# A change to a kernel

A Trainium2 kernel in raw Bass. Each change is traced through the code before it is run; then its result is given, and at the end why.

## The inputs

From the reference program:

~~~python
kernel_name = 'mk_conv_attn_hybrid_d4_conv_nhwc384_r4_16881e'
~~~

The reference program's inputs, by name, type and shape:

~~~text
x: float32 [16, 16, 16, 96]
L0_conv_ln1_w: float32 [96]
L0_conv_ln1_b: float32 [96]
L0_conv_qkv_w: float32 [96, 288]
L0_conv_qkv_b: float32 [288]
L0_conv_proj_w: float32 [96, 96]
L0_conv_proj_b: float32 [96]
L0_conv_rpb_table: float32 [225, 12]
L0_conv_ln2_w: float32 [96]
L0_conv_ln2_b: float32 [96]
L0_conv_mlp_w1: float32 [96, 384]
L0_conv_mlp_b1: float32 [384]
L0_conv_mlp_w2: float32 [384, 96]
L0_conv_mlp_b2: float32 [96]
L1_conv_n1_g: float32 [96]
L1_conv_n1_b: float32 [96]
L1_conv_w_in: float32 [96, 192]
L1_conv_b_in: float32 [192]
L1_conv_k_conv: float32 [3, 3, 1, 192]
L1_conv_on_g: float32 [192]
L1_conv_on_b: float32 [192]
L1_conv_w_out: float32 [192, 96]
L1_conv_b_out: float32 [96]
L1_conv_n2_g: float32 [96]
L1_conv_n2_b: float32 [96]
L1_conv_w1: float32 [96, 384]
L1_conv_b1: float32 [384]
L1_conv_w2: float32 [384, 96]
L1_conv_b2: float32 [96]
L2_attn_Wqkv: float32 [96, 1152]
L2_attn_Wproj: float32 [384, 96]
L2_attn_bproj: float32 [96]
L2_ffn_W1: float32 [384, 96]
L2_ffn_b1: float32 [384]
L2_ffn_W2: float32 [96, 384]
L2_ffn_b2: float32 [96]
L3_attn_Wk: float32 [96, 96]
L3_attn_Wq: float32 [96, 96]
L3_attn_Wv: float32 [96, 96]
L3_attn_Wp: float32 [96, 96]
L3_attn_bp: float32 [96]
L3_ffn_gate_w: float32 [96, 4]
L3_ffn_gate_b: float32 [4]
L3_ffn_w1: float32 [4, 96, 384]
L3_ffn_b1: float32 [4, 384]
L3_ffn_w2: float32 [4, 384, 96]
L3_ffn_b2: float32 [4, 96]
~~~

## The kernel

This version passes the check below. Parts that the changes do not touch are left out, as marked.

~~~python
from contextlib import ExitStack
import numpy as np
import concourse.bass as bass
from concourse import mybir
F32 = mybir.dt.float32
BF16 = mybir.dt.bfloat16
ALU = mybir.AluOpType
ACT = mybir.ActivationFunctionType
AX = mybir.AxisListType
P = 128
IMAGES = 16
SIDE = 16
TOK = SIDE * SIDE
C = 96
# ... lines 15 to 18 left out
WS = 8
WTOK = WS * WS
H0 = 12
D0 = C // H0
# ... lines 23 to 30 left out
GT = 2 * GIMG
# ... lines 32 to 45 left out
class Core:
# ... lines 47 to 49 left out
    def sb(self, name, shape, dt=F32, ctx=None):
        return (ctx or self.ctx).enter_context(self.nc.sbuf_tensor(name, shape, dt))
    def sems(self, prefix, names):
        self.live = {n: self.nc.alloc_semaphore(name=f"{prefix}_{n}") for n in names.split()}
        return self.live
# ... lines 55 to 69 left out
def normalise(pool, k, s, n, count, y, bias, v, r, free):
# ... lines 71 to 74 left out
    after(pool, s["T"], free)
    pool.tensor_tensor(v[:, 0:count, :], var, k.eps[:, 0:count, :], ALU.add).then_inc(s["var"], 1)
    pool.tensor_tensor(y, x, mean.broadcast_to([P, count, C]), ALU.subtract).then_inc(s["centred"], 1)
# ... lines 78 to 82 left out
    pool.tensor_tensor(y, y, r[:, 0:count, :].broadcast_to([P, count, C]), ALU.mult).then_inc(s["y"], 1)
    if bias is not None:
        pool.tensor_tensor(x, x, bias[:, None, :].broadcast_to([P, count, C]), ALU.add).then_inc(s["xb"], 1)
def add_and_stats(dve, k, s, n, count, new, stats, aggr, replace=False):
    x = tiles_of(k.X, n * count, count)
    (dve.tensor_copy(x, new) if replace else dve.tensor_tensor(x, x, new, ALU.add)).then_inc(s["x"], 1)
# ... lines 89 to 92 left out
        last = dve.bn_stats(stats[:, t, :], k.X[:, bass.ds(n * count + t, 1), :])
# ... lines 94 to 97 left out
        last = dve.bn_aggr(aggr[:, t, :], stats[:, t, :])
# ... lines 99 to 101 left out
LN_SEMS = "var centred rstd y xb x bn ag mv "
def setup(k, bank, a):
    nc = k.nc
    s = k.sems("set", "x w ones bv bvwp cst bn ag mv")
    sb = k.sb
# ... lines 107 to 109 left out
    k.identb = sb("identb", [P, P], BF16)
    k.causal = sb("causal", [P, P], BF16)
    k.eps = sb("eps", [P, 8, 1])
    k.minus_half = sb("minus_half", [P, 8, 1])
    k.ones = sb("ones", [P, P])
    k.stats = sb("stats", [P, 8, 6])
    k.aggr = sb("aggr", [P, 8, 2])
    k.v, k.r = sb("ln_v", [P, 8, 1]), sb("ln_r", [P, 8, 1])
    k.Y = [sb(f"Y{i}", [P, 4, C]) for i in range(2)]
    k.hT = [sb(f"hT{i}", [C, 512]) for i in range(2)]
    loads = []
    def weight(name, shape, src, dst=None):
        t = sb(name, shape)
        loads.append((t[:] if dst is None else dst(t), src))
        return t
    def column(name, src):
        return weight(name, [src.shape[0], 1], src[:, None])
# ... lines 127 to 133 stand in the diff
    bv0_wide = sb("bv0_wide", [C, P])
    k.wp0 = weight("w_p0", [C, C], a["L0_conv_proj_w"])
    bp0 = row("w_bp0", a["L0_conv_proj_b"])
    k.bp0 = sb("bp0", [P, C])
    k.headmask = weight("headmask", [C, H0], a["headmask"])
    k.bias0 = sb("bias0", [P, WTOK, H0])
    bias0r = sb("bias0r", [P, WTOK, H0])
    table = a["L0_conv_rpb_table"]
    span = 2 * WS - 1
    for wx in range(2):
        for qy in range(WS):
            src = bass.AP(tensor=table.tensor, offset=qy * span * H0, ap=[[H0, WS], [span * H0, WS], [1, WS * H0]])
            p0 = wx * WTOK + qy * WS
            loads.append((bias0r[p0:p0 + WS].rearrange("q (y x) h -> q y (x h)", y=WS), src))
    def mlp(p, g, b, w1, b1, w2, b2):
        return dict(g=column(p + "g", g), b=column(p + "b", b), w1=weight(p + "w1", [C, HID], w1),
                    b1=weight(p + "b1", [P, KH], b1.rearrange("(k p) -> p k", p=P)),
                    w2=weight(p + "w2", [P, KH, C], w2.rearrange("(k p) c -> p k c", p=P)), b2=row(p + "b2", b2))
    stage = weight("causal_f", [P, P], a["causal"])
    loads.append((k.ident[:], a["ident"]))
    k.late = []
    first, loads = loads, k.late
# ... lines 156 to 158 left out
    k.win = weight("w_in", [C, CI], a["L1_conv_w_in"])
    k.bin = weight("b_in", [C, 2], a["L1_conv_b_in"].rearrange("(j p) -> p j", p=C))
# ... lines 161 to 163 left out
    k.ong = weight("on_g", [C, 2], a["L1_conv_on_g"].rearrange("(j p) -> p j", p=C))
    k.onb = weight("on_b", [C, 2], a["L1_conv_on_b"].rearrange("(j p) -> p j", p=C))
    k.wout = weight("w_out", [C, 2, C], a["L1_conv_w_out"].rearrange("(j p) c -> p j c", p=C))
    k.bout = row("b_out", a["L1_conv_b_out"])
    k.perm = weight("perm", [P, P], a["perm"])
    k.mixer = weight("mixer", [P, 2, TOK], a["mixer"].rearrange("(j p) t -> p j t", p=P))
# ... lines 170 to 177 left out
    k.wv2 = weight("w_v2", [C, H2 * D2], a["L2_attn_Wqkv"][:, 2 * H2 * D2:3 * H2 * D2])
# ... lines 179 to 183 left out
    k.fb1 = weight("f_b1", [P, KH], a["L2_ffn_b1"].rearrange("(k p) -> p k", p=P))
    k.fb2 = row("f_b2", a["L2_ffn_b2"])
    k.wq3 = weight("w_q3", [C, C], a["L3_attn_Wq"])
    k.wkv3 = sb("w_kv3", [C, H3, C + D3])
    for g in range(H3):
        loads.append((k.wkv3[:, g, 0:C].rearrange("c (i d) -> c i d", d=D3),
                      a["L3_attn_Wk"][:, None, g * D3:(g + 1) * D3].broadcast_to([C, H3, D3])))
    loads.append((k.wkv3[:, :, C:C + D3], a["L3_attn_Wv"].rearrange("c (g d) -> c g d", d=D3)))
    k.groupmask = weight("groupmask", [C, H3], a["groupmask"])
    k.ingroup = weight("ingroup", [C, H3], a["ingroup"])
    k.wp3 = weight("w_p3", [C, C], a["L3_attn_Wp"])
    k.bp3 = row("w_bp3", a["L3_attn_bp"])
    k.gw = weight("w_gate", [C, EXPERTS], a["L3_ffn_gate_w"])
    k.gb = row("b_gate", a["L3_ffn_gate_b"])
    k.ew1 = weight("e_w1", [C, EXPERTS, HID], a["L3_ffn_w1"].rearrange("e c h -> c e h"))
    k.eb1 = weight("e_b1", [P, EXPERTS, KH], a["L3_ffn_b1"].rearrange("e (k p) -> p e k", p=P))
    k.ew2 = weight("e_w2", [P, EXPERTS, KH, C], a["L3_ffn_w2"].rearrange("e (k p) c -> p e k c", p=P))
    k.eb2 = weight("e_b2", [P, EXPERTS, C], a["L3_ffn_b2"][None, :, :].broadcast_to([P, EXPERTS, C]))
    k.lower = weight("lower", [P, EXPERTS, EXPERTS], a["lower"][None, :, :].broadcast_to([P, EXPERTS, EXPERTS]))
    k.g76, k.g19 = HID // GROUPS, C // GROUPS
    k.f1 = weight("f_w1", [k.g76, GROUPS, C], a["L2_ffn_W1"][0:GROUPS * k.g76, :].rearrange("(g o) c -> o g c", g=GROUPS))
    k.f2 = weight("f_w2", [k.g19, GROUPS, HID], a["L2_ffn_W2"][0:GROUPS * k.g19, :].rearrange("(g o) c -> o g c", g=GROUPS))
    with nc.Block() as block:
        @block.sync
        def _(sp):
            for wx in range(2):
                for r in range(WS):
                    p0 = wx * WTOK + r * WS
                    src = a["x"].rearrange("b (y i) (v c) d -> v i c (b y) d", i=WS, c=WS)[wx, r]
                    sp.dma_start(k.X[p0:p0 + WS, :, :], src).then_inc(s["x"], 16)
            sp.wait_ge(s["x"], 16 * 2 * WS)
        @block.gpsimd
# ... lines 216 to 221 stand in the diff
            pool.wait_ge(s["w"], 16 * len(first))
            pool.wait_ge(s["ones"], 1)
            pool.tensor_scalar(bv0_wide[:], k.ones[0:C, :], bv0[:], 0.0, ALU.mult, ALU.add).then_inc(s["bv"], 1)
            pool.tensor_copy(k.identb[:], k.ident[:])
            pool.tensor_copy(k.bias0[:], bias0r[:, ::-1, :])
            pool.tensor_copy(k.causal[:], stage[:]).then_inc(s["cst"], 1)
        @block.tensor
        def _(pe):
            pe.wait_ge(s["w"], 16 * len(first))
            pe.wait_ge(s["bv"], 1)
            pe.matmul(bank[0][:, 0:C], bv0_wide[:], k.wp0[:], start=True, stop=True).then_inc(s["bvwp"], 1)
        @block.scalar
        def _(act):
            for dst, src in first:
                act.dma_start(dst, src, allow_slow_non_contiguous=True).then_inc(s["w"], 16)
            act.wait_ge(s["w"], 16 * len(first))
        @block.vector
        def _(dve):
            dve.wait_ge(s["x"], 16 * 2 * WS)
            for n in range(TILES // 4):
                for t in range(4):
                    last = dve.bn_stats(k.stats[:, t, :], k.X[:, bass.ds(n * 4 + t, 1), :])
                last.then_inc(s["bn"], 1)
                after(dve, s["bn"], n + 1)
                for t in range(4):
                    last = dve.bn_aggr(k.aggr[:, t, :], k.stats[:, t, :])
                last.then_inc(s["ag"], 1)
                after(dve, s["ag"], n + 1)
                dve.tensor_copy(tiles_of(k.MV, n * 4, 4), k.aggr[:, 0:4, :]).then_inc(s["mv"], 1)
                after(dve, s["mv"], n + 1)
            dve.wait_ge(s["bvwp"], 1)
            dve.tensor_tensor(k.bp0[:], bank[0][:, 0:C], bp0[:], ALU.add).then_inc(s["cst"], 1)
def window_attention(k, bank):
    nc = k.nc
    s = k.sems("wa", LN_SEMS + "late init bq T hT qk q kx vp v sc add mx sub exp pt pte av rec a oT oTe pj")
    with ExitStack() as ctx:
# ... lines 258 to 266 stand in the diff
        mx = [sb(f"mx{i}", [P, H0, 1]) for i in range(2)]
        PT = sb("pt", [P, 2, 3, P])
        rec = sb("rec", [P, H0 // 2, 2, 1])
        A = [sb(f"a{i}", [P, 2, C]) for i in range(2)]
        AT = sb("at", [C, TOK])
        scale = float(D0) ** -0.5
        with nc.Block() as block:
            @block.sync
            def _(sp):
                for dst, src in k.late:
                    sp.dma_start(dst, src, allow_slow_non_contiguous=True).then_inc(s["late"], 16)
                sp.wait_ge(s["late"], 16 * len(k.late))
            @block.gpsimd
            def _(pool):
                for i in range(2):
                    pool.memset(vb[i][:], 0.0).then_inc(s["bq"], 1)
                pool.wait_ge(s["bq"], 2)
                for i in range(2):
                    pool.memset(vb[i][0:WTOK, :, :, 2 * D0:2 * D0 + 1], 1.0).then_inc(s["init"], 1)
                    pool.wait_ge(s["init"], i + 1)
# ... lines 287 to 293 stand in the diff
                norm(1, 1)
                def body(n, slot, first, last):
                    for t in range(2):
                        after(pool, s["mx"], 2 * n + t + 1)
                        pool.tensor_tensor(S[t][:], S[t][:], mx[t][:].broadcast_to([P, H0, WTOK]), ALU.subtract).then_inc(s["sub"], 1)
                        if t == 0 and exists(n + 2, IMAGES):
                            norm(n + 2, slot)
                pipeline(pool, IMAGES, body)
            @block.tensor
            def _(pe):
                def tokens_t(n, slot):
                    after(pe, s["y"], n + 1)
                    after(pe, s["hT"], n)
                    after(pe, s["oTe"], n - 2)
                    for t in range(2):
                        last = pe.transpose(bank[0][0:C, t * P:(t + 1) * P], k.Y[slot][:, t, :], k.ident[:])
                    last.then_inc(s["T"], 1)
                def queries_keys(n, slot):
                    after(pe, s["hT"], n + 1)
                    after(pe, s["q"], n)
                    after(pe, s["kx"], 2 * n)
                    h = h2[slot][:, :, 0, :]
                    pe.matmul(bank[1][0:C, 0:TOK], k.wqkv0[:, 0:C], h, start=True, stop=True)
                    pe.matmul(bank[1][0:C, TOK:2 * TOK], k.wqkv0[:, C:2 * C], h, start=True, stop=True).then_inc(s["qk"], 1)
                def values(n, slot):
                    after(pe, s["v"], n)
                    for w in range(4):
                        last = pe.matmul(bank[2][:, w * C:(w + 1) * C], h2[slot][:, w, :, :].rearrange("p i k -> p (i k)"), k.wqkv0[:, 2 * C:3 * C], start=True, stop=True)
                    last.then_inc(s["vp"], 1)
                def scores(n, t, slot):
                    after(pe, s["add"], 2 * n + t)
                    for half in range(2):
                        for w in range(2):
                            o = (2 * t + w) * WTOK
                            last = pe.matmul(bank[3 + half][w * WTOK:(w + 1) * WTOK, 0:384], qT[slot][:, o:o + WTOK],
                                             kx[slot][:, half * 6:half * 6 + 6, o:o + WTOK], start=True, stop=True)
                    last.then_inc(s["sc"], 1)
                def probs_t(n, t):
                    after(pe, s["exp"], 2 * n + t + 1)
                    after(pe, s["pte"], 2 * n + t)
                    for j in range(H0 // 2):
                        last = pe.transpose(bank[5 + j // 3][:, (j % 3) * P:(j % 3 + 1) * P],
                                            E[t][:, 2 * j:2 * j + 2, :].rearrange("p h k -> p (h k)"), k.ident[:])
                    last.then_inc(s["pt"], 1)
                def attend(n, t, slot):
                    after(pe, s["pte"], 2 * n + t + 1)
                    after(pe, s["a"], 2 * n + t)
                    after(pe, s["v"], n + 1)
                    if t == 0:
                        after(pe, s["x"], n)
                    for j in range(H0 // 2):
                        for w in range(2):
                            last = pe.matmul(bank[7][w * WTOK:(w + 1) * WTOK, j * 18:(j + 1) * 18],
                                             PT[:, j // 3, j % 3, w * WTOK:(w + 1) * WTOK], vb[slot][:, 2 * t + w, j, :],
                                             start=True, stop=True)
                    last.then_inc(s["av"], 1)
                def outputs_t(n, slot, tokens):
                    after(pe, s["a"], 2 * n + 2)
                    after(pe, s["hT"], tokens)
                    for t in range(2):
                        last = pe.transpose(bank[0][0:C, t * P:(t + 1) * P], A[slot][:, t, :], k.ident[:])
                    last.then_inc(s["oT"], 1)
                def project(n):
                    after(pe, s["oTe"], n + 1)
                    for t in range(2):
                        last = pe.matmul(bank[7][:, t * C:(t + 1) * C], AT[:, t * P:(t + 1) * P], k.wp0[:], start=True, stop=True)
                    last.then_inc(s["pj"], 1)
                tokens_t(0, 0)
                queries_keys(0, 0)
                values(0, 0)
                def body(n, slot, first, last):
                    after(pe, s["kx"], 2 * n + 2)
                    after(pe, s["q"], n + 1)
                    scores(n, 0, slot)
                    if not last:
                        tokens_t(n + 1, 1 - slot)
                    if not first:
                        probs_t(n - 1, 1)
                    if not last:
                        queries_keys(n + 1, 1 - slot)
                    if not first:
                        attend(n - 1, 1, 1 - slot)
                        outputs_t(n - 1, 1 - slot, n + 1 if last else n + 2)
                    scores(n, 1, slot)
                    if not first:
                        project(n - 1)
                    probs_t(n, 0)
                    if not last:
                        values(n + 1, 1 - slot)
                    attend(n, 0, slot)
                pipeline(pe, IMAGES, body)
                probs_t(IMAGES - 1, 1)
                attend(IMAGES - 1, 1, 1)
                outputs_t(IMAGES - 1, 1, IMAGES)
# ... lines 388 to 394 stand in the diff
                    for b in range(2):
                        last = act.activation(PT[:, b, :, :], bank[5 + b][:, 0:384].rearrange("p (j q) -> p j q", j=3), ACT.Copy)
                    last.then_inc(s["pte"], 1)
                def exps(n, t):
                    after(act, s["sub"], 2 * n + t + 1)
                    after(act, s["pt"], 2 * n + t - 1)
                    act.activation(E[t][:], S[t][:], ACT.Exp).then_inc(s["exp"], 1)
                def out_t(n):
                    after(act, s["oT"], n + 1)
                    after(act, s["pj"], n)
                    act.activation(AT[:], bank[0][0:C, 0:TOK], ACT.Copy).then_inc(s["oTe"], 1)
# ... lines 406 to 417 stand in the diff
                    for half in range(2):
                        rows = slice(half * WTOK, (half + 1) * WTOK)
                        src = bank[2][rows, 0:4 * C].rearrange("p (v j i d) -> p v j i d", v=4, i=2, d=D0)
                        last = act.activation(vb[slot][rows, :, :, half * D0:(half + 1) * D0], src[:, :, :, half, :], ACT.Copy)
                    last.then_inc(s["v"], 1)
                tokens(0, 0)
                queries(0, 0)
                values(0, 0)
                def body(n, slot, first, last):
                    if not last:
                        tokens(n + 1, 1 - slot)
                    if not first:
                        pt_out(n - 1, 1)
                    if not last:
                        queries(n + 1, 1 - slot)
                    exps(n, 0)
                    if not first:
# ... lines 435 to 443 left out
            def _(dve):
                def heads_out(n, t, slot):
                    after(dve, s["av"], 2 * n + t + 1)
                    after(dve, s["oT"], n - 1)
                    o = bank[7][:, 0:108].rearrange("p (j c) -> p j c", c=18)
                    dve.reciprocal(rec[:], o[:, :, 16:18, None]).then_inc(s["rec"], 1)
                    after(dve, s["rec"], 2 * n + t + 1)
                    dve.tensor_tensor(A[slot][:, t, :].rearrange("p (j i d) -> p j i d", j=H0 // 2, i=2),
                                      o[:, :, 0:16].rearrange("p j (i d) -> p j i d", i=2),
                                      rec[:].broadcast_to([P, H0 // 2, 2, D0]), ALU.mult).then_inc(s["a"], 1)
                def residual(n):
                    after(dve, s["pj"], n + 1)
                    after(dve, s["xb"], n + 1)
                    add_and_stats(dve, k, s, n, 2, bank[7][:, 0:2 * C].rearrange("p (t c) -> p t c", t=2), k.stats, k.aggr)
                def keys_by_head(n, slot, part):
                    if part == 0:
                        after(dve, s["qk"], n + 1)
# ... lines 461 to 467 stand in the diff
                    after(dve, s["sc"], 2 * n + t + 1)
                    after(dve, s["exp"], 2 * n + t - 1)
                    for half in range(2):
                        hs = slice(half * 6, half * 6 + 6)
                        last = dve.tensor_tensor(S[t][:, hs, :], bank[3 + half][:, 0:384].rearrange("p (h k) -> p h k", h=6),
                                                 k.bias0[:, :, hs].rearrange("p k h -> p h k"), ALU.add)
# ... lines 474 to 479 stand in the diff
                    biased_scores(n, 0)
                    if not first:
                        heads_out(n - 1, 1, 1 - slot)
                    if not last:
                        keys_by_head(n + 1, 1 - slot, 0)
                    if not first:
                        residual(n - 1)
                    if not last:
                        keys_by_head(n + 1, 1 - slot, 1)
                    biased_scores(n, 1)
                    heads_out(n, 0, slot)
                pipeline(dve, IMAGES, body)
                heads_out(IMAGES - 1, 1, 1)
                residual(IMAGES - 1)
def mlp(k, bank, prefix, w):
    nc = k.nc
    s = k.sems(prefix, LN_SEMS + "T hT up gelu down")
    steps = TILES // 4
    with ExitStack() as ctx:
        G = [k.sb(f"{prefix}_G{i}", [P, KH, 512], F32, ctx) for i in range(2)]
        with nc.Block() as block:
# ... lines 501 to 506 left out
            def _(pe):
# ... lines 508 to 515 left out
                def body(n, slot, first):
                    after(pe, s["y"], n + 1)
                    after(pe, s["hT"], n)
                    for t in range(4):
                        last = pe.transpose(bank[6][0:C, t * P:(t + 1) * P], k.Y[slot][:, t, :], k.ident[:])
                    last.then_inc(s["T"], 1)
                    if not first:
                        down(n - 1, 1 - slot)
                    after(pe, s["hT"], n + 1)
                    after(pe, s["gelu"], KH * (n - 1))
                    for j in range(KH):
                        pe.matmul(bank[3 * slot + j][:], w["w1"][:, j * P:(j + 1) * P], k.hT[slot][:], start=True, stop=True).then_inc(s["up"], 1)
# ... lines 528 to 530 left out
            def _(act):
                def body(n, slot, first):
                    after(act, s["down"], n - 1)
                    for j in range(KH):
                        after(act, s["up"], KH * n + j + 1)
                        act.activation(G[slot][:, j, :], bank[3 * slot + j][:], ACT.Gelu, bias=w["b1"][:, j:j + 1]).then_inc(s["gelu"], 1)
                pairs(act, steps, body)
            @block.vector
            def _(dve):
# ... lines 540 to 543 left out
                def body(n, slot, first):
                    after(dve, s["T"], n + 1)
                    after(dve, s["up"], KH * (n - 1))
                    dve.tensor_scalar(k.hT[slot][:], bank[6][0:C, :], w["g"][:], w["b"][:], ALU.mult, ALU.add).then_inc(s["hT"], 1)
# ... lines 548 to 553 left out
def conv_mixer(k, bank):
    nc = k.nc
    s = k.sems("cm", LN_SEMS + "z T hT in p taps acc1 conv ct loc mix bn2 ag2 va2 rs2 z2 zT zTe out diag init")
    with ExitStack() as ctx:
        def sb(name, shape, dt=F32):
            return k.sb("cm_" + name, shape, dt, ctx)
# ... lines 560 to 568 left out
        with nc.Block() as block:
            @block.gpsimd
            def _(pool):
                for i in range(2):
                    last = pool.memset(grid[i][:], 0.0)
                last.then_inc(s["init"], 1)
                for tap in range(9):
                    last = pool.tensor_scalar(diag[:, tap, :], k.ident[0:C, 0:C], k.kconv[:, 1, tap:tap + 1], 0.0, ALU.mult, ALU.add)
                last.then_inc(s["diag"], 1)
                def rstd2(n):
                    after(pool, s["ag2"], n + 1)
                    after(pool, s["z2"], n)
                    pool.tensor_tensor(v2[:], ag2[:, :, 1:2], k.eps[:, 0:2, :], ALU.add).then_inc(s["va2"], 1)
# ... lines 582 to 594 left out
            def _(pe):
# ... lines 596 to 620 left out
                def tokens(n, slot):
                    after(pe, s["y"], n + 1)
                    after(pe, s["hT"], n)
                    for t in range(2):
                        last = pe.transpose(bank[0][0:C, t * P:(t + 1) * P], k.Y[slot][:, t, :], k.ident[:])
                    last.then_inc(s["T"], 1)
                def widen(n, slot):
                    after(pe, s["hT"], n + 1)
                    after(pe, s["p"], n)
                    for j in range(2):
                        last = pe.matmul(bank[1][0:C, j * TOK:(j + 1) * TOK], k.win[:, j * C:(j + 1) * C], k.hT[slot][:, 0:TOK], start=True, stop=True)
# ... lines 632 to 669 left out
            def _(act):
                act.wait_ge(s["init"], 1)
                def zt(n):
                    after(act, s["zT"], n + 1)
                    after(act, s["out"], n)
                    for j in range(2):
                        last = act.activation(ZT[:, j, :, :], bank[5][0:C, j * 2 * P:(j + 1) * 2 * P].rearrange("p (t q) -> p t q", t=2),
                                              ACT.Identity, bias=k.onb[:, j:j + 1], scale=k.ong[:, j:j + 1])
                    last.then_inc(s["zTe"], 1)
                def tokens(n, slot):
                    after(act, s["T"], n + 1)
                    after(act, s["in"], n - 1)
                    for y in range(2):
                        last = act.activation(raster(k.hT[slot][:, 0:TOK], y), bank[0][0:C, y * P:(y + 1) * P].rearrange("p (v i c) -> p v i c", v=2, i=WS),
                                              ACT.Identity, bias=k.b3[:], scale=k.g3[:])
                    last.then_inc(s["hT"], 1)
                def widened(n, slot):
# ... lines 687 to 689 left out
                    for j in range(2):
                        last = act.activation(grid[slot][:, j, 1:1 + SIDE, 1:1 + SIDE],
                                              bank[1][0:C, j * TOK:(j + 1) * TOK].rearrange("p (i c) -> p i c", c=SIDE),
                                              ACT.Identity, bias=k.bin[:, j:j + 1])
# ... lines 694 to 712 left out
            def _(dve):
# ... lines 714 to 734 left out
                def body(n, slot, first, last):
# ... lines 736 to 738 left out
                    for tap in range(9):
# ... lines 740 to 748 left out
                        else:
                            after(dve, s["conv"], 9 * n + tap)
                            dve.scalar_tensor_tensor(out=o, in0=src, scalar=kk, in1=o, op0=ALU.mult, op1=ALU.add).then_inc(s["conv"], 1)
# ... lines 752 to 757 left out
def full_attention(k, bank):
    nc = k.nc
    s = k.sems("fa", LN_SEMS + "init T hT pj e1 e2 sc nm exp rec nrm pt pte av ote out")
    with ExitStack() as ctx:
        def sb(name, shape, dt=F32):
            return k.sb("fa_" + name, shape, dt, ctx)
        qT = [sb(f"q{i}", [P, PAIRS2, TOK]) for i in range(2)]
# ... lines 765 to 770 left out
        PT = [sb(f"pt{i}", [P, 2, TOK]) for i in range(4)]
        OT = [sb(f"ot{i}", [P, PAIRS2, TOK]) for i in range(2)]
        scale = float(D2) ** -0.5
        U = H2
        with nc.Block() as block:
            @block.gpsimd
            def _(pool):
                for t in kz + V:
                    last = pool.memset(t[:], 0.0)
                last.then_inc(s["init"], 1)
# ... lines 781 to 784 left out
            def _(pe):
                def score(n, h, slot):
                    u = U * n + h
                    after(pe, s["exp"], u - 1)
                    for c in range(2):
                        last = pe.matmul(bank[3 + h % 2][:, c * TOK:(c + 1) * TOK], qT[slot][:, h // 2, c * P:(c + 1) * P],
                                         kz[slot][:, h, :], start=True, stop=True)
                    last.then_inc(s["sc"], 1)
                def probs(n, h):
                    u = U * n + h
                    after(pe, s["nrm"], u + 1)
                    after(pe, s["pte"], u - 1)
# ... lines 797 to 800 left out
                    last.then_inc(s["pt"], 1)
                def values(n, p, slot):
                    after(pe, s["pte"], U * n + 2 * p + 2)
# ... lines 804 to 808 left out
                    last.then_inc(s["av"], 1)
# ... lines 810 to 816 left out
                def tokens(m, slot):
# ... lines 818 to 821 left out
                    last.then_inc(s["T"], 1)
                def project(m, j, slot):
                    if j == 0:
                        after(pe, s["hT"], m + 1)
                    b = bank[1 + j % 2]
                    after(pe, s["e1"] if j % 2 == 0 else s["e2"], 3 * m + j // 2)
                    if j < 4:
                        for i in range(2):
                            w = (k.wq2 if j < 2 else k.wk2)[:, 2 * (j % 2) + i, :, :].rearrange("c h d -> c (h d)")
                            last = pe.matmul(b[:, i * TOK:(i + 1) * TOK], w, k.hT[slot][:, 0:TOK], start=True, stop=True)
                    else:
                        last = pe.matmul(b[:, 0:H2 * D2], k.hT[slot][:, (j - 4) * P:(j - 3) * P], k.wv2[:], start=True, stop=True)
                    last.then_inc(s["pj"], 1)
# ... lines 835 to 871 left out
            def _(act):
                def exps(n, h):
                    u = U * n + h
                    after(act, s["nm"], u + 1)
                    after(act, s["pt"], u - 1)
                    after(act, s["rec"], u - 1)
                    for c in range(2):
                        last = act.activation(E[h % 2][:, c, :], bank[3 + h % 2][:, c * TOK:(c + 1) * TOK], ACT.Exp,
                                              bias=nm[h % 2][:, c:c + 1], accum_out=sm[h % 2][:, c:c + 1])
                    last.then_inc(s["exp"], 1)
                def pt_out(n, h):
                    after(act, s["pt"], U * n + h + 1)
                    after(act, s["av"], PAIRS2 * n + h // 2 - 1)
                    act.activation(PT[h % 4][:], bank[5 + h % 2][:].rearrange("p (a b) -> p a b", a=2), ACT.Copy).then_inc(s["pte"], 1)
                def tokens(m, slot):
                    after(act, s["T"], m + 1)
                    after(act, s["pj"], 6 * (m - 1))
                    act.activation(k.hT[slot][:, 0:TOK], bank[0][0:C, 0:TOK], ACT.Copy).then_inc(s["hT"], 1)
                def project(m, j, slot):
                    after(act, s["pj"], 6 * m + 2 * j + 1)
                    if j == 0:
                        after(act, s["sc"], U * (m - 1))
                        act.activation(qT[slot][:, 0:2, :], bank[1][:].rearrange("p (a b) -> p a b", a=2), ACT.Copy, scale=scale).then_inc(s["e1"], 1)
# ... lines 895 to 899 left out
                    else:
                        after(act, s["av"], PAIRS2 * (m - 1))
                        act.activation(V[slot][:, 0, :, 0:D2], bank[1][:, 0:H2 * D2].rearrange("p (h d) -> p h d", d=D2), ACT.Copy).then_inc(s["e1"], 1)
                act.wait_ge(s["init"], 1)
# ... lines 904 to 922 left out
            def _(dve):
                def maxima(n, h):
                    u = U * n + h
                    after(dve, s["sc"], u + 1)
                    after(dve, s["exp"], u - 1)
                    dve.tensor_reduce(nm[h % 2][:], bank[3 + h % 2][:].rearrange("p (a b) -> p a b", a=2), AX.X, ALU.max, negate=True).then_inc(s["nm"], 1)
                def norm(n, h):
                    u = U * n + h
                    after(dve, s["exp"], u + 1)
                    after(dve, s["nrm"], u - 1)
                    dve.reciprocal(rc[h % 2][:], sm[h % 2][:]).then_inc(s["rec"], 1)
                    after(dve, s["rec"], u + 1)
# ... lines 935 to 937 left out
                def pair_out(n, p, slot):
                    after(dve, s["av"], PAIRS2 * n + p + 1)
# ... lines 940 to 945 left out
                def project(m, j, slot):
                    after(dve, s["pj"], 6 * m + 2 * j + 2)
                    if j == 0:
                        after(dve, s["sc"], U * (m - 1))
                        dve.tensor_scalar(qT[slot][:, 2:4, :], bank[2][:].rearrange("p (a b) -> p a b", a=2), scale, None, ALU.mult).then_inc(s["e2"], 1)
# ... lines 951 to 955 left out
                    else:
                        after(dve, s["av"], PAIRS2 * (m - 1))
                        dve.tensor_copy(V[slot][:, 1, :, 0:D2], bank[2][:, 0:H2 * D2].rearrange("p (h d) -> p h d", d=D2)).then_inc(s["e2"], 1)
                dve.wait_ge(s["init"], 1)
# ... lines 960 to 982 left out
def binary_ffn(k, bank):
    nc = k.nc
    s = k.sems("bf", LN_SEMS + "sum mean gt lt sg tw twe T hT up h am ar1 c1 clip gelu down z am2 ar2 c2 zc q2 top0 inv0 top1 inv1")
    with ExitStack() as ctx:
        def sb(name, shape, dt=F32):
            return k.sb("bf_" + name, shape, dt, ctx)
# ... lines 989 to 995 left out
        hT = sb("hT", [C, GT * P])
# ... lines 997 to 1002 left out
        def scales(dve, i, g, src, done):
            after(dve, s[src], g + 1)
            dve.tensor_scalar(cc[:, i, 3:4], ar[:, i:i + 1], EPS_Q, None, ALU.add).then_inc(s[f"top{i}"], 1)
# ... lines 1006 to 1017 left out
        with nc.Block() as block:
# ... lines 1019 to 1038 left out
            def _(pe):
# ... lines 1040 to 1058 left out
                def body(g, slot, first):
                    after(pe, s["y"], g + 1)
                    after(pe, s["hT"], g)
                    for t in range(GT):
                        last = pe.transpose(bank[t // 3][0:C, (t % 3) * P:(t % 3 + 1) * P], Y[slot][:, t, :], k.ident[:])
                    last.then_inc(s["T"], 1)
                    after(pe, s["hT"], g + 1)
                    for j in range(KH):
                        for i in range(2):
                            u = 2 * j + i
                            after(pe, s["h"], 6 * g + u - 3)
                            pe.matmul(bank[2 + u % 4][:, 0:half], w1T[:, j * P:(j + 1) * P], hT[:, i * half:(i + 1) * half], start=True, stop=True).then_inc(s["up"], 1)
# ... lines 1071 to 1075 left out
            def _(act):
                def body(g, slot, first):
                    after(act, s["T"], g + 1)
                    after(act, s["up"], 6 * g)
                    for i in range(2):
                        last = act.activation(hT[:, i * half:(i + 1) * half], bank[i][0:C, 0:half], ACT.Copy)
                    last.then_inc(s["hT"], 1)
                    after(act, s["down"], g - 1)
                    for j in range(KH):
                        for i in range(2):
                            u = 2 * j + i
                            after(act, s["up"], 6 * g + u + 1)
                            act.activation(H[slot][:, j, i * half:(i + 1) * half], bank[2 + u % 4][:, 0:half], ACT.Identity, bias=k.fb1[:, j:j + 1]).then_inc(s["h"], 1)
                    for j in range(KH):
                        after(act, s["clip"], KH * g + j + 1)
                        act.activation(H[slot][:, j, :], H[slot][:, j, :], ACT.Gelu, scale=cc[:, 0, 0:1]).then_inc(s["gelu"], 1)
                groups(act, body)
            @block.vector
            def _(dve):
                for i, (n, w, cols, gt, lt) in enumerate(mats):
                    dve.tensor_reduce(part[0:n, i, :], w[:], AX.X, ALU.add).then_inc(s["sum"], 1)
# ... lines 1097 to 1100 left out
                for i, (n, w, cols, gt, lt) in enumerate(mats):
                    m = mean[0:n, i, :, None].broadcast_to([n, GROUPS, cols])
# ... lines 1103 to 1112 left out
                def output(g):
                    after(dve, s["down"], g + 1)
                    after(dve, s["mv"], g)
                    for b in range(2):
                        dve.tensor_tensor(Z[:, 3 * b:3 * b + 3, :], bank[6 + b][:, 0:3 * C].rearrange("p (t c) -> p t c", t=3),
                                          k.fb2[:, None, :].broadcast_to([P, 3, C]), ALU.add).then_inc(s["z"], 1)
# ... lines 1119 to 1146 left out
def causal_attention(k, bank):
    nc = k.nc
    s = k.sems("ca", LN_SEMS + "T hT pj e qx kv vt v sc nm exp rec nrm pt pte av ote out red own")
    with ExitStack() as ctx:
        def sb(name, shape, dt=F32):
            return k.sb("ca_" + name, shape, dt, ctx)
# ... lines 1153 to 1159 left out
        PT = [sb(f"pt{i}", [P, 3, P]) for i in range(2)]
# ... lines 1161 to 1165 left out
        with nc.Block() as block:
            @block.gpsimd
            def _(pool):
                pool.tensor_copy(own[:], k.ingroup[:, None, :].broadcast_to([C, TOK, H3])).then_inc(s["own"], 1)
# ... lines 1170 to 1173 left out
            def _(pe):
                def score(n, h, slot):
# ... lines 1176 to 1182 left out
                    after(pe, s["exp"], u - 1)
                    pe.matmul(b[:, 0:P], q[:, h * TOK:h * TOK + P], kk[0:C, h * TOK:h * TOK + P], start=True, stop=False, skip_group_check=True)
                    pe.matmul(b[:, P:3 * P], q[:, h * TOK + P:(h + 1) * TOK], kk[0:C, h * TOK:(h + 1) * TOK], start=False, stop=False, skip_group_check=True)
                    pe.matmul(b[:].rearrange("p (a c) -> p a c", a=2)[:, :, 0:P], k.identb[:], k.causal[:, None, :].broadcast_to([P, 2, P]),
                              start=False, stop=True, skip_group_check=True).then_inc(s["sc"], 1)
                def probs(n, h):
                    u = U * n + h
                    after(pe, s["nrm"], u + 1)
                    after(pe, s["pte"], u - 1)
                    for i in range(3):
                        last = pe.transpose(bank[6 + h % 2][:, i * P:(i + 1) * P], E[h % 2][:, i, :], k.ident[:])
                    last.then_inc(s["pt"], 1)
                def values(n, h, slot):
                    u = U * n + h
                    after(pe, s["pte"], u + 1)
# ... lines 1198 to 1203 left out
                    last.then_inc(s["av"], 1)
# ... lines 1205 to 1209 left out
                def tokens(m, slot):
# ... lines 1211 to 1214 left out
                    last.then_inc(s["T"], 1)
                def project(m, j, slot):
                    if j == 0:
                        after(pe, s["hT"], m + 1)
                        after(pe, s["e"], 3 * m - 1)
                        pe.matmul(bank[1][0:C, 0:TOK], k.wq3[:], k.hT[slot][:, 0:TOK], start=True, stop=True).then_inc(s["pj"], 1)
                        return
                    after(pe, s["qx"] if j == 2 else s["e"], m + 1 if j == 2 else 3 * m + j // 2)
                    for i in range(2):
                        last = pe.matmul(bank[1 + j % 2][0:C + D3, i * TOK:(i + 1) * TOK], k.wkv3[:, 2 * j - 2 + i, :], k.hT[slot][:, 0:TOK], start=True, stop=True)
                    last.then_inc(s["pj"], 1)
# ... lines 1226 to 1263 left out
            def _(act):
                def exps(n, h):
                    u = U * n + h
                    after(act, s["nm"], u + 1)
                    after(act, s["pt"], u - 1)
                    after(act, s["rec"], u - 1)
                    for c, lo, hi in parts:
                        last = act.activation(E[h % 2][:, lo:hi, :], bank[4 + h % 2][:, lo * P:hi * P].rearrange("p (a b) -> p a b", b=P), ACT.Exp,
                                              bias=nm[h % 2][:, c:c + 1], accum_out=sm[h % 2][:, c:c + 1])
                    last.then_inc(s["exp"], 1)
                def pt_out(n, h):
                    u = U * n + h
                    after(act, s["pt"], u + 1)
                    after(act, s["av"], u - 1)
                    act.activation(PT[h % 2][:], bank[6 + h % 2][:, 0:3 * P].rearrange("p (a b) -> p a b", b=P), ACT.Copy).then_inc(s["pte"], 1)
                def tokens(m, slot):
                    after(act, s["T"], m + 1)
                    after(act, s["pj"], 4 * (m - 1))
                    act.activation(k.hT[slot][:, 0:TOK], bank[0][0:C, 0:TOK], ACT.Copy).then_inc(s["hT"], 1)
                def project(m, j, slot):
                    after(act, s["pj"], 4 * m + j + 1)
                    after(act, s["sc"], U * (m - 1))
# ... lines 1286 to 1307 left out
            def _(dve):
                def maxima(n, h):
                    u = U * n + h
                    after(dve, s["sc"], u + 1)
                    after(dve, s["exp"], u - 1)
# ... lines 1313 to 1315 left out
                def norm(n, h):
                    u = U * n + h
                    after(dve, s["exp"], u + 1)
                    after(dve, s["nrm"], u - 1)
                    dve.reciprocal(rc[h % 2][:], sm[h % 2][:]).then_inc(s["rec"], 1)
                    after(dve, s["rec"], u + 1)
# ... lines 1322 to 1324 left out
                def head_out(n, h, slot):
                    after(dve, s["av"], U * n + h + 1)
# ... lines 1327 to 1329 left out
                    if h == U - 1:
                        after(dve, s["ote"], U * (n + 1))
                        after(dve, s["out"], n - 1)
                        dve.tensor_reduce(OR[slot][:], OT[:], AX.X, ALU.add).then_inc(s["red"], 1)
# ... lines 1334 to 1337 left out
                def queries(m, slot):
                    after(dve, s["pj"], 4 * m + 1)
                    after(dve, s["sc"], U * (m - 1))
                    dve.tensor_tensor(qx[slot][:], bank[1][0:C, 0:TOK, None].broadcast_to([C, TOK, H3]),
                                      k.groupmask[:, None, :].broadcast_to([C, TOK, H3]), ALU.mult).then_inc(s["qx"], 1)
                def value_rows(n, slot):
                    after(dve, s["vt"], n + 1)
                    after(dve, s["av"], U * (n - 1))
                    dve.tensor_copy(V[slot][:], bank[0][:, 256:256 + 2 * H3 * D3].rearrange("p (j d) -> p j d", d=D3)[:, :, None, :]
                                    .broadcast_to([P, 2 * H3, H3, D3])).then_inc(s["v"], 1)
# ... lines 1348 to 1371 left out
def experts(k, bank, out):
    nc = k.nc
    s = k.sems("ex", LN_SEMS + "T hT gl gate exp up gelu down acc g3 g4 g5 st")
# ... lines 1375 to 1378 left out
    with ExitStack() as ctx:
        def sb(name, shape, dt=F32):
            return k.sb("ex_" + name, shape, dt, ctx)
        L = [sb(f"L{i}", [P, 4, EXPERTS]) for i in range(2)]
        one = sb("one", [P, 4, 1])
# ... lines 1384 to 1390 left out
        with nc.Block() as block:
            @block.gpsimd
            def _(pool):
                def bias(n, slot):
# ... lines 1395 to 1399 left out
                    pool.tensor_tensor(tmp[0][:], b[:, 0].broadcast_to(wide), own[:, :, 0:1].broadcast_to(wide), ALU.mult).then_inc(s["g4"], 1)
                    for e in range(1, EXPERTS):
                        u = (EXPERTS - 1) * n + e
                        after(pool, s["g5"], u - 1)
                        pool.tensor_tensor(tmp[1][:], b[:, e].broadcast_to(wide), own[:, :, e:e + 1].broadcast_to(wide), ALU.mult).then_inc(s["g3"], 1)
                        after(pool, s["g4"], n + 1)
                        after(pool, s["g3"], u)
                        pool.tensor_tensor(tmp[0][:], tmp[0][:], tmp[1][:], ALU.add).then_inc(s["g5"], 1)
# ... lines 1408 to 1410 left out
                    pool.tensor_tensor(x, x, tmp[0][:, None, :, :], ALU.add).then_inc(s["xb"], 1)
# ... lines 1412 to 1414 left out
                def body(n, slot, first, last):
                    if not last:
                        norm(n + 1, 1 - slot)
                    bias(n, slot)
                pipeline(pool, steps, body)
            @block.tensor
            def _(pe):
                def tokens(n, slot):
                    after(pe, s["y"], n + 1)
                    after(pe, s["hT"], n)
                    for t in range(4):
                        last = pe.transpose(bank[4][0:C, t * P:(t + 1) * P], k.Y[slot][:, t, :], k.ident[:])
                    last.then_inc(s["T"], 1)
                def gate(n, slot):
                    after(pe, s["hT"], n + 1)
                    after(pe, s["gate"], GATE * (n - 1) + 1)
                    for t in range(4):
                        last = pe.matmul(bank[5][:, t * EXPERTS:(t + 1) * EXPERTS], k.hT[slot][:, t * P:(t + 1) * P], k.gw[:], start=True, stop=True)
                    last.then_inc(s["gl"], 1)
                def up(n, e, slot):
                    for j in range(KH):
                        v = KH * e + j
                        after(pe, s["gelu"], UP * n + v + 1 - NB)
                        pe.matmul(bank[v % NB][:], k.ew1[:, e, j * P:(j + 1) * P], k.hT[slot][:], start=True, stop=True).then_inc(s["up"], 1)
# ... lines 1439 to 1463 left out
            def _(act):
                def tokens(n, slot):
                    after(act, s["T"], n + 1)
                    after(act, s["up"], UP * (n - 1))
                    after(act, s["gl"], n - 1)
                    act.activation(k.hT[slot][:], bank[4][0:C, :], ACT.Copy).then_inc(s["hT"], 1)
                def exps(n, slot):
                    after(act, s["gate"], GATE * n + 3)
                    act.activation(L[slot][:], L[slot][:], ACT.Exp).then_inc(s["exp"], 1)
                tokens(0, 0)
                exps(0, 0)
                def body(n, slot, first, last):
                    for e in range(EXPERTS):
                        u = EXPERTS * n + e
                        after(act, s["down"], u - 1)
                        for j in range(KH):
                            after(act, s["up"], KH * u + j + 1)
                            act.activation(G[e % 2][:, j, :], bank[(KH * e + j) % NB][:], ACT.Gelu, bias=k.eb1[:, e, j:j + 1]).then_inc(s["gelu"], 1)
# ... lines 1482 to 1487 left out
            def _(dve):
                def logits(n, slot):
# ... lines 1490 to 1492 left out
                    dve.tensor_tensor(L[slot][:], bank[5][:, 0:4 * EXPERTS].rearrange("p (t e) -> p t e", e=EXPERTS),
                                      k.gb[:, None, :].broadcast_to(full), ALU.add).then_inc(s["gate"], 1)
# ... lines 1495 to 1497 left out
                    dve.tensor_tensor(L[slot][:], L[slot][:], one[:].broadcast_to(full), ALU.subtract).then_inc(s["gate"], 1)
                def top2(n, slot):
                    w = L[slot]
                    after(dve, s["exp"], n + 1)
                    dve.tensor_reduce(one[:, :, 0], w[:], AX.X, ALU.add).then_inc(s["gate"], 1)
# ... lines 1503 to 1505 left out
                    dve.tensor_tensor(w[:], w[:], one[:].broadcast_to(full), ALU.mult).then_inc(s["gate"], 1)
                    after(dve, s["gate"], GATE * n + 6)
                    other, own = w[:, :, None, :].broadcast_to(square), w[:, :, :, None].broadcast_to(square)
# ... lines 1509 to 1511 left out
                    dve.tensor_tensor(ge[:], ge[:], k.lower[:, None, :, :].broadcast_to(square), ALU.mult).then_inc(s["gate"], 1)
# ... lines 1513 to 1515 left out
                    dve.tensor_reduce(rank[:], gt[:], AX.X, ALU.add).then_inc(s["gate"], 1)
# ... lines 1517 to 1521 left out
                    dve.tensor_reduce(one[:, :, 0], w[:], AX.X, ALU.add).then_inc(s["gate"], 1)
                    after(dve, s["gate"], GATE * n + 14)
                    dve.tensor_scalar(one[:], one[:], 1e-9, None, ALU.add).then_inc(s["gate"], 1)
# ... lines 1525 to 1527 left out
                    dve.tensor_tensor(w[:], w[:], one[:].broadcast_to(full), ALU.mult).then_inc(s["gate"], 1)
                def accumulate(n, e, slot):
# ... lines 1530 to 1535 left out
                    for t in range(4):
                        x = k.X[:, bass.ds(n * 4 + t, 1), :]
                        dve.scalar_tensor_tensor(out=x, in0=bank[6 + e % 2][:, None, t * C:(t + 1) * C], scalar=L[slot][:, t, e:e + 1],
                                                 in1=x, op0=ALU.mult, op1=ALU.add).then_inc(s["acc"], 1)
# ... lines 1540 to 1563 left out
        bank = [ctx.enter_context(nc.psum_tensor(f"bank{i}", [P, 512], F32)) for i in range(8)]
# ... lines 1565 to 1571 left out
def constants():
# ... lines 1573 to 1579 left out
    return {
# ... lines 1581 to 1583 left out
        "headmask": (np.arange(C)[:, None] // D0 == np.arange(H0)[None, :]).astype(f),
# ... lines 1585 to 1601 left out
~~~

## The check

Each version is built for the chip and then run in the instruction-level simulator with its race detector on. The run must end, and the outputs must be finite and agree with the reference within bounds. A version can fail by a data race, a semaphore race, a deadlock, NaN or inf, wrong values, a read of memory that it has not written, or a refusal by the build. The simulator fills memory that was never written with NaN and refuses most reads of bytes that still belong to an earlier tile. The race detector takes semaphore waits and drains, with what follows from them, as order. Queue order serves between TensorE's matmuls and transposes, except in the row-tile case below; on another engine it does not order a compute instruction's write after an earlier compute instruction's read, whatever the distance. It also counts as data races, when nothing orders them, two engines on one PSUM bank and 32-partition quadrant, reads included; two matmuls from different row tiles of one tiling mode into one bank and quadrant; and two Pool instructions in which different Q7 cores both read or both write the same 16 partitions, the cores being counted from each operand's start partition. A wait on an engine's compute instruction covers its earlier compute instructions. Most reads of SBUF or PSUM bytes last written under another tensor's name are refused, padding included.

## Change 1, to the kernel above

~~~diff
--- before.py
+++ after.py
@@ -127,7 +127,7 @@
     def row(name, src):
         return weight(name, [P, src.shape[0]], src[None, :].broadcast_to([P, src.shape[0]]))
     k.g1, k.b1 = column("w_g1", a["L0_conv_ln1_w"]), column("w_b1", a["L0_conv_ln1_b"])
-    k.wqkv0 = weight("w_qkv0", [C, 3 * C], a["L0_conv_qkv_w"])
+    k.wqkv0 = weight("w_qkv0", [P, 3 * C], a["L0_conv_qkv_w"], lambda t: t[0:C, :])
     k.bq0 = column("w_bq0", a["L0_conv_qkv_b"][0:C])
     k.bk0 = column("w_bk0", a["L0_conv_qkv_b"][C:2 * C])
     bv0 = column("w_bv0", a["L0_conv_qkv_b"][2 * C:3 * C])
@@ -216,6 +216,7 @@
         def _(pool):
             pool.memset(k.eps[:], LN_EPS).then_inc(k.started, 1)
             pool.memset(k.minus_half[:], -0.5)
+            pool.memset(k.wqkv0[C:P, :], 0.0)
             for t in (k.wq2, k.wk2, k.wp2, k.ones):
                 last = pool.memset(t[:], 1.0 if t is k.ones else 0.0)
             last.then_inc(s["ones"], 1)
@@ -258,9 +259,9 @@
         def sb(name, shape, dt=F32):
             return k.sb("wa_" + name, shape, dt, ctx)
         bqs = sb("bqs", [C, 1])
-        h2 = [sb(f"h2{i}", [C, 4, 2, WTOK]) for i in range(2)]
-        qT = [sb(f"q{i}", [C, TOK]) for i in range(2)]
-        kx = [sb(f"kx{i}", [C, H0, TOK]) for i in range(2)]
+        h2 = [sb(f"h2{i}", [P, 4, 2, WTOK]) for i in range(2)]
+        qT = [sb(f"q{i}", [P, TOK]) for i in range(2)]
+        kx = [sb(f"kx{i}", [P, H0, TOK]) for i in range(2)]
         vb = [sb(f"vb{i}", [P, 4, H0 // 2, 2 * D0 + 2]) for i in range(2)]
         S = [sb(f"s{i}", [P, H0, WTOK]) for i in range(2)]
         E = [sb(f"e{i}", [P, H0, WTOK]) for i in range(2)]
@@ -287,7 +288,10 @@
                     pool.memset(vb[i][WTOK:P, :, :, 2 * D0 + 1:2 * D0 + 2], 1.0).then_inc(s["bq"], 1)
                     pool.wait_ge(s["bq"], 3 + i)
                 pool.tensor_scalar(bqs[:], k.bq0[:], scale, 0.0, ALU.mult, ALU.add).then_inc(s["bq"], 1)
-                pool.wait_ge(s["bq"], 5)
+                for t in h2 + qT + kx:
+                    last = pool.memset(t[C:P], 0.0)
+                last.then_inc(s["bq"], 1)
+                pool.wait_ge(s["bq"], 6)
                 def norm(n, slot):
                     normalise(pool, k, s, n, 2, k.Y[slot][:, 0:2, :], k.bp0, k.v, k.r, n - 1)
                 norm(0, 0)
@@ -388,7 +392,7 @@
                 project(IMAGES - 1)
             @block.scalar
             def _(act):
-                act.wait_ge(s["bq"], 5)
+                act.wait_ge(s["bq"], 6)
                 def pt_out(n, t):
                     after(act, s["pt"], 2 * n + t + 1)
                     after(act, s["av"], 2 * n + t)
@@ -406,12 +410,12 @@
                 def tokens(n, slot):
                     after(act, s["T"], n + 1)
                     after(act, s["vp"], n - 1)
-                    act.activation(h2[slot][:], bank[0][0:C, 0:TOK].rearrange("p (v k) -> p v k", v=4)[:, :, None, :].broadcast_to([C, 4, 2, WTOK]),
+                    act.activation(h2[slot][0:C], bank[0][0:C, 0:TOK].rearrange("p (v k) -> p v k", v=4)[:, :, None, :].broadcast_to([C, 4, 2, WTOK]),
                                    ACT.Identity, bias=k.b1[:], scale=k.g1[:]).then_inc(s["hT"], 1)
                 def queries(n, slot):
                     after(act, s["qk"], n + 1)
                     after(act, s["sc"], 2 * n - 2)
-                    act.activation(qT[slot][:], bank[1][0:C, 0:TOK], ACT.Identity, bias=bqs[:], scale=scale).then_inc(s["q"], 1)
+                    act.activation(qT[slot][0:C], bank[1][0:C, 0:TOK], ACT.Identity, bias=bqs[:], scale=scale).then_inc(s["q"], 1)
                 def values(n, slot):
                     after(act, s["vp"], n + 1)
                     after(act, s["av"], 2 * n - 2)
@@ -461,7 +465,7 @@
                         after(dve, s["q"], n + 1)
                         after(dve, s["sc"], 2 * n - 2)
                     hs = slice(part * 6, part * 6 + 6)
-                    dve.scalar_tensor_tensor(out=kx[slot][:, hs, :], in0=bank[1][0:C, None, TOK:2 * TOK].broadcast_to([C, 6, TOK]),
+                    dve.scalar_tensor_tensor(out=kx[slot][0:C, hs, :], in0=bank[1][0:C, None, TOK:2 * TOK].broadcast_to([C, 6, TOK]),
                                              scalar=k.bk0[:], in1=k.headmask[:, hs, None].broadcast_to([C, 6, TOK]),
                                              op0=ALU.add, op1=ALU.mult).then_inc(s["kx"], 1)
                 def biased_scores(n, t):
@@ -474,6 +478,7 @@
                     last.then_inc(s["add"], 1)
                     after(dve, s["add"], 2 * n + t + 1)
                     dve.tensor_reduce(mx[t][:, :, 0], S[t][:], AX.X, ALU.max).then_inc(s["mx"], 1)
+                dve.wait_ge(s["bq"], 6)
                 for part in range(2):
                     keys_by_head(0, 0, part)
                 def body(n, slot, first, last):
~~~

### Trace

1. The diff, hunk by hunk.
- Hunk 1: `w_qkv0` grows from [96, 288] to [128, 288]; its DMA (in `first`, semaphore `set_w`) writes rows 0:96 only.
- Hunk 2: a new Pool `memset(k.wqkv0[C:P, :], 0.0)` in `setup`, partitions 96:128, with no increment of its own.
- Hunk 3: `h2`, `qT`, `kx` grow from 96 to 128 partitions; free shapes unchanged.
- Hunk 4: six new Pool memsets of `t[C:P]` over `h2 + qT + kx`; the last increments `bq`; Pool waits for 6 instead of 5.
- Hunk 5: ScalarE's opening wait becomes `bq >= 6`.
- Hunk 6: ScalarE writes `h2[slot][0:C]` and `qT[slot][0:C]`.
- Hunk 7: VectorE writes `kx[slot][0:C, hs, :]`.
- Hunk 8: a new `dve.wait_ge(s["bq"], 6)` before the first `keys_by_head`.

2. Space. Partitions grow, bytes per partition do not: `kx` stays 12 x 256 x 4 = 12,288 bytes per slot. An allocation of fewer partitions reserves its bytes on all 128 anyway, so the SBUF total is unchanged.

3. Hunks 1 and 2, writers of `wqkv0`. The DMA writes partitions 0:96 and the memset 96:128, which are disjoint. `len(first)` is unchanged, so `16 * len(first)` still matches. Is the memset complete before TensorE reads it? It precedes the loop ending in `last.then_inc(s["ones"], 1)`, and Pool executes `pool.wait_ge(s["ones"], 1)`, which covers its earlier instructions. After that comes `bv`, which TensorE waits on with `pe.wait_ge(s["bv"], 1)` in `setup`, before any matmul of `window_attention`. The pad rows are zero when first read.

4. Hunk 2, neighbours on Pool. The new memset is the first operand in this run that does not start at partition 0. Its neighbours with no wait between are the memsets of `eps`, `minus_half` [128, 8, 1], then `wq2`, `wk2`, `wp2` and `ones` [128, 128]. The check counts two Pool instructions in which different Q7 cores both write the same 16 partitions, the cores being counted from each operand's start partition. Counted so, `wqkv0[96:128]` has core 0 on partitions 96:112 and core 1 on 112:128. The memsets of `eps[:]`, `minus_half[:]` and `ones[:]` start at 0, so partitions 96:112 fall to core 6 and 112:128 to core 7. Does a wait separate them? `pool.memset(k.eps[:], LN_EPS).then_inc(k.started, 1)` increments, but no printed Pool wait follows. The first Pool wait, `pool.wait_ge(s["w"], ...)`, comes after all seven memsets, and it is a DMA semaphore. The Trainium skill, "GPSIMD Engine Reference", states that consecutive Pool instructions are no barrier between the cores: each core starts its share of the next instruction when its own share is done. So `minus_half` (core 6 writing 96:112) and the new memset (core 0 writing 96:112) are unordered.

5. Is the rule about bytes or about partitions? The tensors differ, so the bytes are disjoint. The check's wording names "the same 16 partitions", and includes the case where both instructions read, which only makes sense as a conflict on the partition group and not on data. The passing code gives a cross-check. In `window_attention` it has `pool.wait_ge(s["bq"], 2)`, then a memset of `vb[i][0:WTOK, ..., 16:17]`, then `pool.wait_ge(s["init"], i + 1)`, then a memset of `vb[i][WTOK:P, ..., 17:18]`, then `pool.wait_ge(s["bq"], 3 + i)`. The bytes of these memsets are disjoint from one another, yet every operand starting at partition 64 is fenced by a wait on both sides. The last fence, `bq >= 4`, separates the write of `vb[1][64:128]` from `tensor_scalar(bqs[:], ...)`, a different tensor on partitions 0:96, with which it shares partitions 64:96 under different cores. Data dependence does not explain that wait; the partition rule does. The new memset in `setup` has no such fence on either side, and the pair in step 4 matches the rule as worded.

6. Hunk 4, semaphore count on `bq`. Two `vb` clears give 1, 2; wait 2. For i = 0: `init` 1, then `bq` 3, wait 3. For i = 1: `init` 2, `bq` 4, wait 4. The `tensor_scalar` gives 5, the last new memset 6. Six increments in all, so a wait for 6 needs every one of them. The old wait for 5 is gone from both Pool and ScalarE. No semaphore race and no deadlock here.

7. Hunk 4, neighbours on Pool. Before the six memsets stands `tensor_scalar(bqs[:], k.bq0[:], ...)` with no wait between; it touches partitions 0:96, the memsets 96:128, so no group of 16 is shared. The six memsets all start at 96, so cores 0 and 1 keep the same groups throughout. The earlier `vb[1][64:128]` write is closed by `bq >= 4`. The following `norm(0, 0)` on 128 partitions comes after `pool.wait_ge(s["bq"], 6)`. This hunk is fenced.

8. Readers of the new rows. `queries_keys(0, 0)` reads `h2[0][:, :, 0, :]` on 128 partitions after `hT >= 1`; ScalarE raises `hT` in `tokens(0, 0)` after `act.wait_ge(s["bq"], 6)`, so the zeros precede the read. `values` reads `h2` later on the same engine. `scores(0, 0, 0)` follows `kx >= 2` and `q >= 1`, both raised behind a wait for 6. Slot 1 (n = 1, ..., 15) was zeroed in the same group, and no later instruction writes rows 96:128, so trips 7 and 15 read zeros too.

9. Shapes and values. `wqkv0[:, 0:C]` is [128, 96] against `h` with 128 partitions, output `bank[1][0:C]`. In `values`, the stationary operand is [128, 128] and the moving [128, 96]. In `scores`, `qT[:, o:o+64]` is [128, 64] and `kx[:, 6 heads, 64]` gives 384 columns. K is 128 on both sides everywhere, and the pad adds 0 x 0. All row positions remain 0. ScalarE's outputs `[0:C]` match the 96-partition inputs, bias and scale; VectorE's output matches `headmask` and `bk0`. Results are unchanged.

10. Other users of `k.wqkv0`: only the three printed matmul sites slice it. Lines 32 to 69, holding `after` and `pipeline`, are left out.

11. Weighing. Counts, initialisation, shapes and values all close. The open finding is steps 4 and 5: the memset of `wqkv0[96:128]` sits between unfenced full-height Pool memsets, with cores 0 and 1 against cores 6 and 7 on the same partition groups. It holds on every schedule and occurs at the start of `setup`. The remaining doubt is whether the detector also requires overlapping bytes; the fences in the passing code suggest it does not. The forecast is a data race on Pool in `setup`.

Verdict before the run: it fails with a data race (chance of passing: 24 in 100).

### Result

The version failed with a data race.

~~~text
RaceCondition: Serialization hazard (Pool instruction with Q7 core 6 writing SBUF partitions 96-111 then Pool instruction with Q7 core 0 writing SBUF partitions 96-111): the earlier instruction is Pool instruction #6 and engine Pool is only synchronized with Pool instructions through #4 when the current instruction issues; two Q7 cores both reading, or both writing, the same 16 SBUF partitions at the same time can corrupt data and hang the Pool engine (seen on trn2 hardware). Make the Pool engine wait for the earlier instruction's completion before it issues the current one.
Earlier instruction:
I-72 :  PL Memset out=[dt.float32@minus_half_set:[[8, 128], [1, 8]]] mode=Const constant=3204448256 
Current instruction:
I-73 :  PL Memset out=[dt.float32@w_qkv0_set+27648:[[288, 32], [1, 288]]] mode=Const constant=0 
~~~

## Trying a fix

Steps 4 and 5 found this: Pool instruction #6 (`minus_half`, core 6) and the `w_qkv0` memset (core 0) both write partitions 96-111, synchronized only through #4. The memset needs waits on both sides; `ones` already supplies the first, and `identb`'s copy needs the second.

~~~diff
--- before.py
+++ after.py
@@ -217,5 +217,4 @@
             pool.memset(k.eps[:], LN_EPS).then_inc(k.started, 1)
             pool.memset(k.minus_half[:], -0.5)
-            pool.memset(k.wqkv0[C:P, :], 0.0)
             for t in (k.wq2, k.wk2, k.wp2, k.ones):
                 last = pool.memset(t[:], 1.0 if t is k.ones else 0.0)
@@ -223,4 +222,6 @@
             pool.wait_ge(s["w"], 16 * len(first))
             pool.wait_ge(s["ones"], 1)
+            pool.memset(k.wqkv0[C:P, :], 0.0).then_inc(s["ones"], 1)
+            pool.wait_ge(s["ones"], 2)
             pool.tensor_scalar(bv0_wide[:], k.ones[0:C, :], bv0[:], 0.0, ALU.mult, ALU.add).then_inc(s["bv"], 1)
             pool.tensor_copy(k.identb[:], k.ident[:])
~~~

The wait for `ones` at 1 closes every earlier full-height memset, and the wait at 2 closes the pad memset before `bv0_wide` and `identb`. The second increment comes after the first wait on Pool, so the count has no race. TensorE still gets the zeros through `bv`. In `window_attention`, `bqs` uses partitions 0 to 95 and the pads 96 to 127, behind a wait for 6. The remaining risk is a fault that the early stop hid. Chance of passing: 90 in 100.

The patched version passed the check.

The run confirms that the race on Pool is gone; the patched version was not run on a chip. The patch cures the fault and keeps every padded tensor. The pad memset gives up its place before the wait for the `w` loads, and the second wait also holds back `bv0_wide`; it could stand just before `identb`'s copy. The forecast's "behind a wait for 6" is loose: the `window_attention` pad memsets precede that wait. The numbers #6 and #4 come from the message, not from steps 4 and 5.

## Why change 1 failed

The deciding rule comes from the check and the message: different Q7 cores, counted from each operand's start partition, may not write the same 16 partitions unordered, even in different tensors. The memsets of `eps` and `minus_half` were safe in the passing kernel because both start at partition 0.

The message reports corruption and hangs seen on trn2. The Trainium skill, "GPSIMD Engine Reference", agrees that consecutive Pool instructions are no barrier between cores.

The trace in hindsight. Step 4 decided it, and step 5's reading of the fences around `vb[i][WTOK:P]` supported the partition rule. One slip does not bear on the verdict: step 10 says that lines 32 to 69 are left out, but lines 46 and 50 to 54 among them are printed.

The result settles step 11's doubt: the detector needs no overlapping bytes.

Step 10's "only the three printed matmul sites" can be checked only as far as the lines are printed. Step 7's clearance of the six pad memsets was not reached by the failing run; it agrees with the pass of the patched version, which tested them together with the rest.

To carry over. When a change adds or moves a Pool instruction, number the Q7 cores from each operand's start partition and compare with the Pool instructions before and after it that no wait separates from it, also where the new operand starts at 0 and the other does not. A group of 16 partitions that both instructions write, or both read, under different cores needs a completion wait or an explicit drain between them even when the tensors differ.
